# A change to a kernel

A Trainium2 kernel in raw Bass. Each change is traced through the code before it is run; then its result is given, and at the end why.

## The inputs

From the reference program:

~~~python
kernel_name = 'mk_conv_attn_hybrid_d4_conv_nchw256_r4_144818'
~~~

The reference program's inputs, by name, type and shape:

~~~text
x: float32 [8, 64, 16, 16]
L0_conv_Wg: float32 [32, 64]
L0_conv_bg: float32 [32]
L0_conv_Wt: float32 [32, 64]
L0_conv_bt: float32 [32]
L0_conv_Wp: float32 [32, 64]
L0_conv_bp: float32 [32]
L0_conv_Ww: float32 [64, 32]
L0_conv_bw: float32 [64]
L0_conv_gamma: float32 [64]
L0_conv_beta: float32 [64]
L1_conv_w3: float32 [64, 64, 3, 3]
L1_conv_w1: float32 [64, 64, 1, 1]
L1_conv_b11: float32 [64]
L1_conv_b12: float32 [64]
L1_conv_b13: float32 [64]
L1_conv_b21: float32 [64]
L1_conv_b22: float32 [64]
L1_conv_b23: float32 [64]
L1_conv_g1: float32 [64]
L1_conv_be1: float32 [64]
L1_conv_m1: float32 [64]
L1_conv_v1: float32 [64]
L1_conv_g2: float32 [64]
L1_conv_be2: float32 [64]
L1_conv_m2: float32 [64]
L1_conv_v2: float32 [64]
L1_conv_a1: float32 [64]
L1_conv_a2: float32 [64]
L2_attn_Wq: float32 [64, 512]
L2_attn_Wk: float32 [64, 512]
L2_attn_Wv: float32 [64, 512]
L2_attn_Wu: float32 [512, 64]
L2_attn_bu: float32 [64]
L2_ffn_gate_w: float32 [64, 8]
L2_ffn_gate_b: float32 [8]
L2_ffn_W1: float32 [8, 64, 128]
L2_ffn_b1: float32 [8, 128]
L2_ffn_W2: float32 [8, 128, 64]
L2_ffn_b2: float32 [8, 64]
L3_attn_W_Q: float32 [64, 64]
L3_attn_W_V: float32 [64, 64]
L3_attn_W_O: float32 [64, 64]
L3_ffn_gate_w: float32 [64, 16]
L3_ffn_gate_b: float32 [16]
L3_ffn_w1: float32 [16, 64, 128]
L3_ffn_w2: float32 [16, 64, 128]
L3_ffn_w3: float32 [16, 128, 64]
~~~

## The kernel

This version passes the check below. Parts that the changes do not touch are left out, as marked.

~~~python
from contextlib import ExitStack
import math
import numpy as np
import concourse.bass as bass
from concourse import mybir
F32 = mybir.dt.float32
F32R = mybir.dt.float32r
BF16 = mybir.dt.bfloat16
ALU = mybir.AluOpType
ACT = mybir.ActivationFunctionType
AX = mybir.AxisListType
P = 128
B, C, IMG = 8, 64, 16
N = IMG * IMG
G, J, U = 2, B // 2, N // P
TILES = B * U
TOK = B * N
IC = 32
POOLED = N // 4
HEADS = 8
EXP2, EXP3, HID = 8, 16, 128
CHUNK = 512
CHUNKS = TOK // CHUNK
CT = CHUNK // P
BLK = 32
NB = N // BLK
# ... lines 27 to 29 left out
EPS_BN, EPS_LN, EPS_VAR, EPS_L2 = 1e-5, 1e-5, 1e-6, 1e-8
PAIRS = G * HEADS // 2
NEWTON = (J - 1) * PAIRS
HIDDEN_SCORE = -30000.0
VECS = ["bpg_bt", "bw", "gamma", "beta", "b11", "b12", "b13", "b21", "b22", "b23",
        "g1", "be1", "m1", "v1", "g2", "be2", "m2", "v2", "a1", "a2"]
# ... lines 36 to 42 stand in the diff
    _at += _w
NCONST = _at
def newton_scales():
    low = (10 * C * np.finfo(np.float32).eps) ** 2 / C
    scales = []
    for _ in range(NEWTON):
        scale = 2.0 / (1.0 + max(low, 1e-2)) if low < 0.9 else 1.0
        scales.append(scale)
        low = min(scale * v * (2.0 - scale * v) for v in (low, 1.0))
    assert low > 1 - 1e-7
    return np.array(scales)
def constants():
    out = np.zeros((P, NCONST), np.float32)
    def put(name, a):
        at, w = CO[name]
        a = np.asarray(a, np.float32)
        out[:a.shape[0], at:at + w] = a.reshape(a.shape[0], w)
# ... lines 60 to 62 left out
    half = C // 2
# ... lines 64 to 73 left out
    onehot = (blk[:, None] == np.arange(NB)[None, :]).astype(np.float32)
    put("expand", onehot.T)
    haar = []
    for level in range(LEVELS):
        size = N // 2 ** level
        for k in range(2 ** level):
            v = np.zeros(N)
            v[k * size:k * size + size // 2] = 1 / math.sqrt(size // 2)
            v[k * size + size // 2:(k + 1) * size] = -1 / math.sqrt(size // 2)
            haar.append(v)
    haar = np.stack(haar, 1)
    def by_tile(a):
        return np.asarray(a, np.float32).reshape(U, P, -1).transpose(1, 0, 2)
    put("basis", by_tile(haar @ haar[::BLK].T))
    put("inblock", by_tile(onehot))
    put("own", by_tile(onehot))
    put("below", by_tile(np.arange(NB)[None, :] < blk[:, None]))
    count = np.zeros((N, 9), np.float32)
    count[:, :NB] = np.clip(tok[:, None] - BLK * np.arange(NB)[None, :], 0, BLK)
    count[:, NB] = 1
# ... lines 94 to 99 stand in the diff
    put("scale", by_tile(1.0 / np.sqrt(float(C)) / np.sqrt(tok + 1.0)))
    return out
def hybrid_kernel(nc, io, out):
    ctx = ExitStack()
    with ctx:
        def sb(name, shape, dt=F32):
            return ctx.enter_context(nc.sbuf_tensor(name, shape, dt))
        sems = {}
        def S(name):
            if name not in sems:
                sems[name] = ctx.enter_context(nc.semaphore(name))
            return sems[name]
        consts = sb("consts", [P, NCONST])
        vec = sb("vec", [P, len(VECS)])
        def con(name):
            at, w = CO[name]
            return consts[:, at:at + w]
        def v_(name):
            return vec[:, VI[name]:VI[name] + 1]
        ident = con("ident")
# ... lines 120 to 123 left out
        theta = theta_qk[0:IC, :].rearrange("p (b n) -> p b n", b=B)
        QK = theta_qk[:, :].rearrange("p (a t h c) -> p a t h c", a=2, t=TILES, h=2)
        probT_rot = sb("probT_rot", [P, TOK])
# ... lines 127 to 133 stand in the diff
        RN = f_both[:, :].rearrange("p a t (h c) -> p (a t h c)", h=2).rearrange(
            "p (t h a c) -> p t h a c", t=TILES, h=2, a=2)
        f_prob = sb("f_prob", [P, TILES, POOLED])
# ... lines 137 to 150 left out
        va, vb = va_vb[:, 0:J * N], va_vb[:, J * N:2 * J * N]
        prob = va_vb[:].rearrange("p (k u n) -> p k u n", k=4, u=U)
        r1 = sb("r1", [P, J * N])
        x2 = sb("x2", [P, J * N])
# ... lines 155 to 161 stand in the diff
        wkT, wvT = wkvT[:, 0], wkvT[:, 1]
        wu = sb("wu", [C, HEADS, C])
# ... lines 164 to 194 left out
        gb3 = sb("gb3", [P, EXP3])
        logit = sb("logit", [P, TILES, EXP3])
        top8 = sb("top8", [P, TILES, 8])
        gexp = w3n[:, TILES * EXP3:2 * TILES * EXP3].rearrange("p (t e) -> p t e", e=EXP3)
        gsel = w3n[:, 0:TILES * EXP3].rearrange("p (t e) -> p t e", e=EXP3)
        gates = sb("gates", [P, TILES, 2, C])
        gcol = sb("gcol", [P, 2, TILES])
        b2two = sb("b2two", [P, C])
        in2, in3 = sb("in2", [P, 2, HID + 1]), sb("in3", [P, 2, 2 * HID + 1])
        out2, out3 = sb("out2", [P, 2, C + 1]), sb("out3", [P, 2, C])
        wp1 = sb("wp1", [P, 2, 2, HID], F32R)
        wp2 = sb("wp2", [P, 2, 2, HID], F32R)
        pick = sb("pick", [P, 2, HID], F32R)
        gatesT = keys_gates
# ... lines 209 to 217 left out
        V3 = f_prob
# ... lines 219 to 224 left out
        t9 = sb("t9", [P, U, B, 9])
        s9 = sb("s9", [P, 8, U, B])
        dcol = sb("dcol", [P, TILES])
        n2 = sb("n2", [P, 3, TILES * 2])
# ... lines 229 to 236 stand in the diff
            return ps[:, a:b, :].rearrange("p a n -> p (a n)")
        def upto(eng, name, j, a_round, more):
# ... lines 239 to 241 left out
        def attention_steps(eng, step, in_loop=None):
# ... lines 243 to 251 left out
        qs = [(j, u, g) for j in range(J) for u in range(U) for g in range(G)]
        def step_of(eng, name):
            done = [0]
            def step(ins):
                done[0] += 1
                ins.then_inc(S(name), 1)
                eng.wait_ge(S(name), done[0])
# ... lines 259 to 261 left out
        def _(sp):
# ... lines 263 to 290 left out
            for which, experts, w_in, w_out, n in ((2, EXP2, in2, out2, 2), (3, EXP3, in3, out3, 3)):
                nm = f"f{which}_"
# ... lines 293 to 304 left out
        def ffn(gp, which):
            experts, w_in, parts = {2: (EXP2, in2, [wp1]), 3: (EXP3, in3, [wp1, wp2])}[which]
            nm = f"f{which}_"
            n = len(parts)
            with gp.Fori(0, experts // 2) as i:
                for e in range(2):
# ... lines 311 to 315 left out
                    for k, part in enumerate(parts):
# ... lines 317 to 319 left out
                        gp.tensor_tensor(part[:, e, 1, :], src, part[:, e, 0, :].bitcast(F32),
                                         ALU.subtract).then_inc(S(nm + "w_split"), 1)
# ... lines 322 to 336 left out
        def _(gp):
# ... lines 338 to 344 left out
            gp.memset(b2two[:], 0.0).then_inc(S("b2_zeroed"), 1)
            gp.memset(gates[:], 0.0).then_inc(S("gates_zeroed"), 1)
            gp.wait_ge(S("gate_loaded"), 64)
            for raw, parts in ((gw2, gw2p), (gw3, gw3p)):
                step(gp.tensor_copy(parts[:, 0, :], raw[:]))
                gp.tensor_tensor(parts[:, 1, :], raw[:], parts[:, 0, :].bitcast(F32),
                                 ALU.subtract).then_inc(S("gate_split"), 1)
            gp.wait_ge(S("bu_loaded"), 16)
            gp.wait_ge(S("ln_normalised"), TILES)
            for u in range(2):
                t8 = T[:, 8 * u:8 * u + 8, :]
                gp.tensor_tensor(t8, t8, bu[:].unsqueeze(1).broadcast_to([P, 8, C]),
                                 ALU.add).then_inc(S("t_biased"), 1)
            ffn(gp, 2)
# ... lines 359 to 366 stand in the diff
                               ACT.Copy).then_inc(S("ln_high"), 1)
        def gate_act(act, n):
            experts = (EXP2, EXP3)[n]
            act.wait_ge(S("gate_shifted"), n + 1)
            act.activation(gexp[:, :, 0:experts], logit[:, :, 0:experts],
# ... lines 372 to 378 stand in the diff
            upto(eng, "pv_done", j, PAIRS, PAIRS + n // 2 - 1)
            dst = pT[:, n % 4].rearrange("p u n -> p (u n)")
            src = ps[:, 3 + n % 2, :]
            if n % 2 == 0:
                eng.activation(dst, src, ACT.Copy).then_inc(S("pT_even"), 1)
            else:
                eng.tensor_copy(dst, src).then_inc(S("pT_odd"), 1)
        def attention_act(act):
            def key_high(j, k):
                upto(act, "k_projected", j, PAIRS, k + 1)
                upto(act, "scores_ready", j, 2 * PAIRS, 2 * k - 2)
                act.activation(KH[:, k % 2].rearrange("p h n -> p (h n)"), ps[:, 0, :],
                               ACT.Copy).then_inc(S("kh_ready"), 1)
            def exponentials(j, n):
                upto(act, "max_ready", j, 2 * PAIRS, n + 1)
                upto(act, "p_turned", j, 2 * PAIRS, n - 3)
                for u in range(U):
                    ins = act.activation(prob[:, n % 4, u, :], ps[:, 1 + n % 2, u * N:(u + 1) * N], ACT.Exp,
                                         bias=negmax[:, n % 4, u:u + 1], accum_out=rowsum[:, n % 4, u:u + 1])
                ins.then_inc(S("probs_ready"), 1)
            def value_copy(j, m, u):
                upto(act, "v_projected", j, G * U, U * m + u + 1)
                upto(act, "pv_done", j, PAIRS, PAIRS + 4 * m - 4)
                act.activation(vproj[:, m % 2, u, :], ps[:, 7, :], ACT.Copy).then_inc(S("v_ready"), 1)
            def out_copy(j, m):
                upto(act, "pv_done", j, PAIRS, PAIRS + 4 * m + 4)
                upto(act, "out_turned", j, G, G + m)
                act.activation(outT[:], ps[:, 5, 0:N], ACT.Copy).then_inc(S("outT_ready"), 1)
            def step(j, k, there):
                if there(k + 2):
                    key_high(j, k + 2)
                if there(k + 1):
                    exponentials(j, 2 * k + 2)
                if there(k):
                    transposed_copy(act, j, 2 * k)
                if k % 4 == 3 and there(k + 1):
                    value_copy(j, (k + 1) // 4, 0)
                if k % 4 == 0 and there(k):
                    value_copy(j, k // 4, 1)
                if there(k + 1):
                    exponentials(j, 2 * k + 3)
                if k % 4 == 0 and there(k - 1):
                    out_copy(j, k // 4 - 1)
            act.preload_act_table(ACT.Exp)
            attention_steps(act, step)
        @block.scalar
        def _(act):
            act.wait_ge(S("vec_loaded"), 16)
            for p in range(4):
                act.wait_ge(S("l0_projected"), p + 1)
                act.activation(theta[:, 2 * p:2 * p + 2, :].rearrange("p a n -> p (a n)"),
                               ps[2 * IC:3 * IC, p, :], ACT.Identity,
                               bias=vec[2 * IC:3 * IC, 0:1]).then_inc(S("theta_ready"), 1)
# ... lines 432 to 438 left out
            for d in range(2):
                act.activation(AH[:, :, d, :], ps[:, 7, :].rearrange("p (h c) -> p h c", c=C), ACT.Copy,
                               scale=1.0 / math.sqrt(C)).then_inc(S("fold_high"), 1)
            act.wait_ge(S("folded"), 2)
            act.activation(GH[:], ps[:, 6, :], ACT.Copy).then_inc(S("fold_high"), 1)
            act.wait_ge(S("f_shifted"), 1)
            act.activation(f_exp[:], f_sub[:], ACT.Exp).then_inc(S("f_exp_ready"), 1)
            for p in range(2):
                act.wait_ge(S("f_transposed"), p + 1)
                act.activation(probT[:, p * 512:(p + 1) * 512], ps[0:C, p, :],
                               ACT.Copy).then_inc(S("probT_act"), 1)
# ... lines 450 to 454 left out
            act.activation(col[:, 11:14], col[:, 8:11], ACT.Sqrt).then_inc(S("bn_std_ready"), 1)
# ... lines 456 to 465 left out
            act.activation(T[:, 0:8, :].rearrange("p t c -> p (t c)"), ps[:, 4, :],
                           ACT.Copy).then_inc(S("T_act"), 1)
            ln_act(act, 0)
            attention_act(act)
            ln_act(act, 1)
            gate_act(act, 0)
            act.sem_inc(S("f2_act"), 8)
            act.preload_act_table(ACT.Gelu)
            with act.Fori(0, EXP2 // 2) as i:
                for k in range(2 * CHUNKS):
                    e = k // CHUNKS
                    act.wait_ge(S("f2_h_ready"), i * 8 + (k + 1))
                    act.wait_ge(S("f2_hid_ready"), i * 8 + (8 + k - 1))
                    act.wait_ge(S(f"f2_out{e}"), i * 16 + 16)
                    act.activation(act_out[:, k % 2, :], ps[:, k % 2, :], ACT.Gelu,
                                   bias=out2[:, e, C:C + 1]).then_inc(S("f2_act"), 1)
            act.wait_ge(S("f2_out_chunk"), 8 + CHUNKS * EXP2)
            act.activation(sums[:, 0, :], ps[:, 6, :], ACT.Copy).then_inc(S("f2_sum_act"), 1)
            ln_act(act, 2)
            for q in range(0, TILES, 2):
                act.wait_ge(S("qkv_ready"), q // 2 + 1)
                z = ps[:, q // 2, 0:384].rearrange("p (g c) -> p g c", g=2)
                act.activation(QK[:, :, q:q + 2].rearrange("p a t h c -> p t a (h c)"),
                               z[:, :, 0:P].rearrange("p g (a c) -> p g a c", a=2),
                               ACT.Copy).then_inc(S("qk_evac"), 1)
                act.activation(V3[:, q:q + 2, :], z[:, :, P:192], ACT.Copy).then_inc(S("qk_evac"), 1)
# ... lines 492 to 496 left out
            act.activation(n2[:, 1, :], n2[:, 0, :], ACT.Sqrt).then_inc(S("norm_ready"), 1)
            act.wait_ge(S("qk8_ready"), 1)
            act.activation(q8[:], ps[0:C, 0, 0:64].rearrange("p (b n) -> p b n", n=NB),
                           ACT.Copy).then_inc(S("qk8_evac"), 1)
            act.activation(k8[:], ps[C:P, 0, 0:64].rearrange("p (b n) -> p b n", n=NB),
# ... lines 502 to 517 stand in the diff
            with act.Fori(0, EXP3 // 2) as i:
                for k in range(2 * CHUNKS):
                    act.wait_ge(S("f3_h_ready"), i * 8 + (k + 1))
                    act.wait_ge(S("f3_glu"), i * 8 + (8 + k - 1))
                    act.activation(act_out[:, k % 2, :], ps[:, k % 2, :],
                                   ACT.Silu).then_inc(S("f3_act"), 1)
            act.wait_ge(S("f3_out_chunk"), 8 + CHUNKS * EXP3)
            act.activation(yfin[:, 0:512], ps[:, 6, :], ACT.Copy).then_inc(S("out_ready"), 1)
        def ln_pe(pe, n):
# ... lines 527 to 548 stand in the diff
        def attention_pe(pe):
            def keys(j, k):
                upto(pe, "xcur_ready", j, G, k // 4 + 1)
# ... lines 552 to 617 left out
            def step(j, k, there):
                in_loop = not isinstance(j, int)
                if there(k + 1):
                    scores(j, 2 * k + 2)
                if there(k + 2):
                    keys(j, k + 2)
                if in_loop:
                    newton_a(j, k - 2)
                if there(k):
                    turn(j, 2 * k)
                if there(k + 1):
                    scores(j, 2 * k + 3)
                if k % 4 == 3 and there(k + 1):
                    value(j, (k + 1) // 4, 0)
                if k % 4 == 0 and there(k):
                    value(j, k // 4, 1)
                if k % 4 == 1 and there(k - 2):
                    turn_out(j, k // 4 - 1, there)
                if in_loop:
                    newton_b(j, k - 2)
                if there(k):
                    turn(j, 2 * k + 1)
                if there(k - 1):
                    products(j, k - 1)
            pe.wait_ge(S("fold_split"), 3)
            pe.wait_ge(S("nsx_ready"), 2)
# ... lines 644 to 650 stand in the diff
            left = {2: "f2_act", 3: "f3_glu"}[which]
            def hidden(i, k):
                e, c = (k // CHUNKS) % 2, k % CHUNKS
                if c == 0:
                    pe.wait_ge(S(nm + "w_split"), i * (2 * n) + (2 * n + n * (k // CHUNKS + 1)))
# ... lines 656 to 661 left out
                mm.then_inc(S(nm + "h_ready"), 1)
            def spread(i, k):
                e, c = (k // CHUNKS) % 2, k % CHUNKS
                chunk = slice(c * CHUNK, (c + 1) * CHUNK)
                pe.wait_ge(S(nm + "hid_ready"), i * 8 + (8 + k - 1))
                pe.matmul(ps[:, 4 + c % 2, :], pick[:, e, :], gatesT[:, chunk],
                          start=True, stop=True).then_inc(S(nm + "spread"), 1)
            def output(i, k):
                e, c = k // CHUNKS, k % CHUNKS
                if c == 0:
                    pe.wait_ge(S(nm + f"out{e}"), i * 16 + 16)
                pe.wait_ge(S(nm + "hid_ready"), i * 8 + (8 + k + 1))
                half = slice(C * (c % 2), C * (c % 2) + C)
                pe.matmul(ps[half, 6 + c // 2, :], w_out[:, e, 0:C], hid[:, c, :], start=False,
                          stop=False, skip_group_check=True).then_inc(S(nm + "out_chunk"), 1)
            def pairs(i, last):
                for k in range(0, 8, 2):
                    ahead = () if last and k == 6 else (k + 2, k + 3)
                    for kk in ahead:
                        hidden(i, kk)
                    output(i, k)
# ... lines 683 to 694 stand in the diff
        def l3_pe(pe):
            pe.wait_ge(S("qkvw_ready"), 6)
            for q in range(TILES):
                if q % 2 == 0:
                    pe.wait_ge(S("ln_low"), 12)
                for part in range(2):
                    mm = pe.matmul(ps[:, q // 2, (q % 2) * 192:(q % 2 + 1) * 192], XS[:, q * P:(q + 1) * P],
                                   qkvw[:, part, :], start=(part == 0), stop=(part == 1))
                if q % 2 == 1:
# ... lines 704 to 711 stand in the diff
                pe.matmul(ps[:, 6 + p, :], con("lower"), V3[:, 8 * p:8 * p + 8, :].rearrange("p t c -> p (t c)"),
                          start=True, stop=True).then_inc(S("prefix_ready"), 1)
            pe.wait_ge(S("rn_ready"), 2)
            for j in range(J):
# ... lines 716 to 728 left out
            for u in range(U):
                mm = pe.matmul(ps[:, 2, u * 64:(u + 1) * 64], con("expand")[0:NB, u * P:(u + 1) * P],
# ... lines 731 to 753 stand in the diff
                pe.matmul(ps[0:96, p, :], w0[h, :], x0[h, jj * 512:(jj + 1) * 512],
                          start=True, stop=True).then_inc(S("l0_projected"), 1)
# ... lines 756 to 825 left out
            attention_pe(pe)
            pe.wait_ge(S("nsx_ready"), NEWTON + 2)
# ... lines 828 to 840 stand in the diff
                    mm = pe.transpose(ps[:, b, t * P:(t + 1) * P], sums[:, b, t * P:(t + 1) * P], ident)
                mm.then_inc(S("f2_turned"), 1)
            ln_pe(pe, 2)
# ... lines 844 to 855 stand in the diff
            q2 = QK[:, 1].rearrange("p (j r) h c -> p j (r h c)", j=J)
            cos = con("cos").unsqueeze(1).broadcast_to([P, J, 256])
            def by_j(a):
                return a.rearrange("p (j r) -> p j r", j=J)
# ... lines 860 to 864 left out
            tt(r_1, m_a[:], m_b[:], ALU.subtract).then_inc(S("r1h_ready"), 1)
            dve.wait_ge(S("rope_pool"), 2)
            tt(r_2, m_c[:], m_d[:], ALU.add).then_inc(S("r2h_ready"), 1)
            dve.wait_ge(S("rsq_ready"), 2)
            step(tt(m_b[:], m_a[:], m_c[:], ALU.add))
            dve.tensor_reduce(n2[:, 0, :], m_b[:].rearrange("p (r c) -> p r c", c=32), AX.X,
                              ALU.add).then_inc(S("n2_ready"), 1)
            dve.wait_ge(S("norm_ready"), 1)
            step(ts(n2[:, 2, :], n2[:, 1, :], EPS_L2, None, ALU.add))
            step(dve.reciprocal(n2[:, 0, :], n2[:, 2, :]))
            for half in range(2):
# ... lines 876 to 881 stand in the diff
            step(dve.tensor_reduce(dcol[:], m_a[:].rearrange("p (t c) -> p t c", c=C), AX.X, ALU.add))
            def table(name):
                return con(name).rearrange("p (u n) -> p u n", u=U).unsqueeze(2).broadcast_to([P, U, B, 9])
# ... lines 885 to 903 left out
            for u in range(U):
                ins = ts(s9[:, 2, u], s9[:, 0, u], con("invn")[:, u:u + 1], EPS_VAR, ALU.mult, ALU.max)
                ins.then_inc(S("a_var_half"), 1)
# ... lines 907 to 913 left out
            tt(z9[:], z9[:], over(s9[:, 5]), ALU.subtract).then_inc(S("z_ready"), 1)
# ... lines 915 to 919 left out
            def blocks(name):
                return con(name).rearrange("p (u n) -> p u n", u=U).unsqueeze(2).broadcast_to([P, U, B, NB])
            tt(p8[:], e9[:, :, :, 0:NB], blocks("below"), ALU.mult).then_inc(S("p8_ready"), 1)
            for u in range(U):
                ins = dve.tensor_copy(of_u(pdia[:], u), e9[:, u, :, NB].rearrange("p (j g) -> p j g", g=G))
                step(ins)
            dve.nop().then_inc(S("pdia_ready"), 1)
            step(tt(t9[:, :, :, 0:NB], e9[:, :, :, 0:NB], blocks("own"), ALU.mult))
# ... lines 928 to 936 stand in the diff
            step(tt(ma, ps[:, 6:8, :].rearrange("p a (t c) -> p (a t) c", c=C),
# ... lines 938 to 944 stand in the diff
        def _(dve):
            step = step_of(dve, "dve_step")
            tt, ts, stt = dve.tensor_tensor, dve.tensor_scalar, dve.scalar_tensor_tensor
            for p in range(4):
                dve.wait_ge(S("l0_projected"), p + 1)
                ins = dve.tensor_reduce(pooled[:, 2 * p:2 * p + 2, :].rearrange("p b n -> p (b n)")
                                        .rearrange("p (r w) -> p r w", w=IMG // 2),
                                        ps[0:2 * IC, p, :].rearrange("p (r a w b) -> p r w a b", a=2, b=2, w=IMG // 2),
                                        AX.XY, ALU.max)
            step(ins)
            dve.wait_ge(S("vec_loaded"), 16)
            ts(pg[:], pooled[:], vec[0:2 * IC, 0:1], None, ALU.add).then_inc(S("pg_ready"), 1)
            dve.wait_ge(S("fold_high"), 3)
            for d in range(2):
                stt(AL[:, :, d, :], ps[:, 7, :].rearrange("p (h c) -> p h c", c=C), 1.0 / math.sqrt(C),
                    AH[:, :, d, :].bitcast(F32), ALU.mult, ALU.subtract).then_inc(S("fold_split"), 1)
            tt(GL[:], ps[:, 6, :], GH[:].bitcast(F32), ALU.subtract).then_inc(S("fold_split"), 1)
# ... lines 962 to 965 left out
            def wide(c, n=POOLED, t=TILES):
                return c.unsqueeze(2).broadcast_to([P, t, n])
            step(dve.tensor_reduce(f_col[:, 0, :], f, AX.X, ALU.max))
            tt(f_sub[:], f, wide(f_col[:, 0, :]), ALU.subtract).then_inc(S("f_shifted"), 1)
# ... lines 970 to 978 left out
            tt(f_prob[:], f_exp[:], wide(f_col[:, 2, :]), ALU.mult).then_inc(S("f_prob_ready"), 1)
            dve.wait_ge(S("ns_norm_done"), 1)
            step(dve.reciprocal(nsc[:, 1:2], ps[0:C, 7, C:C + 1]))
            ts(nsX[:, 1, :], nsAT[:, 0, :], nsc[:, 1:2], None, ALU.mult).then_inc(S("nsx_ready"), 1)
            ts(nsX[:, 0, :], nsA[:], nsc[:, 1:2], None, ALU.mult).then_inc(S("nsx_ready"), 1)
# ... lines 984 to 1013 left out
            ts(col[:, 8:9], ps[:, 6, 1:2], EPS_BN, None, ALU.add).then_inc(S("bn_var_ready"), 1)
# ... lines 1015 to 1020 left out
            for p in range(2):
                s = slice(p * 512, (p + 1) * 512)
                step(ts(va[:, s], wy[:, s], col[:, 28:29], col[:, 29:30], ALU.mult, ALU.add))
                tt(x1[:, s], va[:, s], x0[:, s], ALU.add).then_inc(S("x1_ready"), 1)
# ... lines 1025 to 1047 left out
            dve.tensor_copy(T[:, 8:16, :].rearrange("p t c -> p (t c)"), ps[:, 5, :]).then_inc(S("T_vec"), 1)
            dve.wait_ge(S("T_act"), 1)
            dve.wait_ge(S("T_vec"), 1)
            def layer_norm(n):
                for q in range(TILES):
# ... lines 1053 to 1069 stand in the diff
                    low = XS[C:P, p * 512:(p + 1) * 512]
                    tt(low, ps[C:P, p, :], low.bitcast(F32), ALU.subtract).then_inc(S("ln_low"), 1)
# ... lines 1072 to 1083 stand in the diff
                dve.wait_ge(S("gate_exp"), n + 1)
                step(tt(gs, ge, gs, ALU.mult))
                step(dve.tensor_reduce(gcol[:, 0, :], (ge, gs)[n], AX.X, ALU.add))
                step(dve.reciprocal(gcol[:, 1, :], gcol[:, 0, :]))
                dve.wait_ge(S("gates_zeroed"), 1)
                for d in range(2):
                    tt(gates[:, :, d, 0:experts], gs, wide(gcol[:, 1, :], experts),
                       ALU.mult).then_inc(S("gates_ready"), 1)
# ... lines 1092 to 1098 stand in the diff
                dve.wait_ge(S("ln_low"), 4)
                src = XS[:].bitcast(F32).rearrange("p (j u g n) -> p j u g n", j=J, u=U, g=G)
                at = j + m // 2
                at = slice(at, at + 1) if isinstance(at, int) else bass.ds(at, 1)
                dve.tensor_copy(xcur[:, m % 2, :].rearrange("p (u n) -> p u n", u=U).unsqueeze(1),
                                src[:, at, :, m % 2, :]).then_inc(S("xcur_ready"), 1)
            def key_low(j, k):
                upto(dve, "kh_ready", j, PAIRS, k + 1)
                tt(KL[:, k % 2].rearrange("p h n -> p (h n)"), ps[:, 0, :],
                   KH[:, k % 2].rearrange("p h n -> p (h n)").bitcast(F32),
                   ALU.subtract).then_inc(S("kl_ready"), 1)
# ... lines 1110 to 1115 left out
            def scale_eye(j, n):
                upto(dve, "probs_ready", j, 2 * PAIRS, n + 1)
                dve.reciprocal(rowinv[:, n % 4, :], rowsum[:, n % 4, :]).then_inc(S("rowinv_ready"), 1)
                upto(dve, "rowinv_ready", j, 2 * PAIRS, n + 1)
                upto(dve, "p_turned", j, 2 * PAIRS, n - 1)
                tt(scaled_eye[:, n % 2], ident.unsqueeze(1).broadcast_to([P, U, P]),
                   rowinv[:, n % 4, :].unsqueeze(2).broadcast_to([P, U, P]), ALU.mult).then_inc(S("eye_scaled"), 1)
            def add_out(j, m):
# ... lines 1124 to 1127 left out
                tt(t, t, ps[:, 7, 0:U * C].rearrange("p (u c) -> p u c", u=U).unsqueeze(1),
                   ALU.add).then_inc(S("stream_added"), 1)
# ... lines 1130 to 1134 left out
            def newton_y(j, s):
                ts(nsZ[:], ident[0:C, 0:C], nscoef[:, s, 1:2], None, ALU.mult).then_inc(S("nsz_ready"), 1)
# ... lines 1137 to 1164 left out
            dve.sem_inc(S("stream_added"), G)
# ... lines 1166 to 1170 left out
            tt(query_or_key(1, 1), raw, query_or_key(0, 1).bitcast(F32), ALU.subtract).then_inc(S("qkvw_ready"), 2)
            dve.wait_ge(S("stream_added"), G + G * J)
            layer_norm(1)
            gate(0)
            def weigh(which, src, i, k):
                nm = f"f{which}_"
                dve.wait_ge(S(nm + "spread"), i * 8 + (8 + k + 1))
                dve.wait_ge(S(nm + "out_chunk"), i * 8 + (8 + k - 3))
                tt(hid[:, k % 4, :], src[:, k % 2, :], ps[:, 4 + k % 2, :],
                   ALU.mult).then_inc(S(nm + "hid_ready"), 1)
            dve.sem_inc(S("f2_hid_ready"), 8)
            with dve.Fori(0, EXP2 // 2) as i:
                for k in range(2 * CHUNKS):
                    dve.wait_ge(S("f2_act"), i * 8 + (8 + k + 1))
                    weigh(2, act_out, i, k)
            dve.wait_ge(S("f2_out_chunk"), 8 + CHUNKS * EXP2)
            dve.tensor_copy(sums[:, 1, :], ps[:, 7, :]).then_inc(S("f2_sum_vec"), 1)
            for b in range(2):
                dve.wait_ge(S("f2_turned"), b + 1)
                t = T[:, 8 * b:8 * b + 8, :].rearrange("p (h i) c -> p i h c", h=2)
                step(tt(t, t, ps[:, b, :].rearrange("p (i h c) -> p i h c", i=4, h=2), ALU.add))
            layer_norm(2)
            l3_vector(dve, step, tt, ts, stt)
            layer_norm(3)
            gate(1)
            dve.sem_inc(S("f3_glu"), 8)
            dve.sem_inc(S("f3_hid_ready"), 8)
            with dve.Fori(0, EXP3 // 2) as i:
                for k in range(0, 2 * CHUNKS, 2):
                    for kk in (k, k + 1):
                        dve.wait_ge(S("f3_act"), i * 8 + (kk + 1))
                        dve.wait_ge(S("f3_hid_ready"), i * 8 + (8 + kk - 1))
                        tt(glu[:, kk % 2, :], ps[:, 2 + kk % 2, :], act_out[:, kk % 2, :],
                           ALU.mult).then_inc(S("f3_glu"), 1)
                    for kk in (k, k + 1):
                        dve.wait_ge(S("f3_glu"), i * 8 + (8 + kk + 1))
                        weigh(3, glu, i, kk)
            dve.wait_ge(S("f3_out_chunk"), 8 + CHUNKS * EXP3)
# ... lines 1209 to 1214 left out
        return np.concatenate([m, m], axis=0)
# ... lines 1216 to 1223 left out
        return np.concatenate([t, t], axis=2) if dup else t
    def twice_in(w):
        return np.concatenate([w, w], axis=1)
# ... lines 1227 to 1272 left out
~~~

## The check

Each version is built for the chip and then run in the instruction-level simulator with its race detector on. The run must end, and the outputs must be finite and agree with the reference within bounds. A version can fail by a data race, a semaphore race, a deadlock, NaN or inf, wrong values, a read of memory that it has not written, or a refusal by the build. The simulator fills memory that was never written with NaN and refuses most reads of bytes that still belong to an earlier tile.

## Change 1, to the kernel above

~~~diff
--- before.py
+++ after.py
@@ -36,7 +36,7 @@
 VI = {n: i for i, n in enumerate(VECS)}
 CONSTS = [("ident", P), ("halfavg", P), ("cos", 256), ("sin", 256), ("lower", P), ("expand", U * P),
           ("basis", U * NB), ("inblock", U * NB), ("own", U * NB), ("below", U * NB),
-          ("count", U * 9), ("mask", U * 9), ("invn", U), ("scale", U), ("fold", C), ("newton", 2 * NEWTON)]
+          ("count", U * 9), ("mask", U * 9), ("invn", U), ("scale", U), ("sameb", B), ("fold", C), ("newton", 2 * NEWTON)]
 CO, _at = {}, 0
 for _n, _w in CONSTS:
     CO[_n] = (_at, _w)
@@ -94,6 +94,7 @@
     put("count", by_tile(count))
     put("mask", by_tile(np.where(count > 0, 0.0, HIDDEN_SCORE)))
     put("invn", by_tile(1.0 / (tok + 1.0)))
+    put("sameb", p[:, None] // NB % B == np.arange(B)[None, :])
     put("fold", p[:, None] % C == np.arange(C)[None, :])
     f = newton_scales()
     put("newton", np.tile(np.stack([-f * f, 2 * f], axis=1).reshape(1, -1), (P, 1)))
@@ -127,7 +128,8 @@
         probT = probT_rot[0:C, :]
         R = probT_rot[:, :].rearrange("p (a t h c) -> p a t h c", a=2, t=TILES, h=2)
         pooled = sb("pooled", [2 * IC, B, POOLED])
-        pg = sb("pg", [2 * IC, B, POOLED])
+        pg_vsum = sb("pg_vsum", [P, B, C])
+        pg = pg_vsum[0:2 * IC]
         gw = sb("gw", [C, B, C])
         f_both = sb("f_both", [P, 2, TILES, POOLED])
         f_sub, f_exp = f_both[:, 0], f_both[:, 1]
@@ -155,7 +157,7 @@
         T = sb("T", [P, TILES, C])
         ln6 = sb("ln6", [P, TILES, 6])
         lnc = sb("lnc", [P, 8, TILES])
-        xn2 = sb("xn2", [P, TILES, 2, C])
+        xn = sb("xn", [P, TILES, C])
         XS = sb("XS", [P, TILES * P], F32R)
         wqT = sb("wqT", [C, HEADS, C])
         wkvT = sb("wkvT", [C, 2, HEADS, P])
@@ -229,8 +231,8 @@
         pown = sb("pown", [P, TILES])
         pdia = sb("pdia", [P, TILES])
         p8 = sb("p8", [P, U, B, NB])
-        p8T = wkvT[0:NB].rearrange("p a h n -> p (a h n)")
-        vsum = pg[0:NB]
+        p8T = sb("p8T", [P, P])
+        vsum = pg_vsum
         yfin = x2
         ps = ctx.enter_context(nc.psum_tensor("ps", [P, 8, 512], F32))
         def banks(a, b):
@@ -359,8 +361,6 @@
             l3_pool(gp)
             ffn(gp, 3)
         def ln_act(act, n):
-            act.wait_ge(S("ln_var"), n + 1)
-            act.activation(lnc[:, 6, :], lnc[:, 5, :], ACT.Sqrt).then_inc(S("ln_std"), 1)
             for p in range(4):
                 act.wait_ge(S("ln_transposed"), 4 * n + p + 1)
                 act.activation(XS[:, p * 512:(p + 1) * 512], ps[:, p, :],
@@ -372,7 +372,7 @@
                            ACT.Exp).then_inc(S("gate_exp"), 1)
             for p in range(4):
                 act.wait_ge(S("gates_transposed"), 4 * n + p + 1)
-                act.activation(gatesT[:, p * 512:(p + 1) * 512], ps[:, p, :],
+                act.activation(gatesT[:, p * 512:(p + 1) * 512], ps[:, 4 + p, :],
                                ACT.Copy).then_inc(S("gates_high"), 1)
         def transposed_copy(eng, j, n):
             upto(eng, "p_turned", j, 2 * PAIRS, n + 1)
@@ -502,16 +502,12 @@
                            ACT.Copy).then_inc(S("qk8_evac"), 1)
             act.wait_ge(S("F8_ready"), 1)
             act.activation(F8[:], ps[0:NB, 1, 0:64], ACT.Copy).then_inc(S("F8_evac"), 1)
-            act.wait_ge(S("vsum_ready"), 1)
-            act.activation(vsum[:].rearrange("p b c -> p (b c)"), ps[0:NB, 3, :], ACT.Copy).then_inc(S("vsum_evac"), 1)
             act.wait_ge(S("a_var_ready"), 1)
             act.activation(s9[:, 3], s9[:, 2], ACT.Sqrt).then_inc(S("a_std_ready"), 1)
             act.wait_ge(S("z_ready"), 1)
             act.activation(e9[:], z9[:], ACT.Exp).then_inc(S("e9_ready"), 1)
-            for p in range(2):
-                act.wait_ge(S("p8T_ready"), p + 1)
-                act.activation(p8T[:, p * 512:(p + 1) * 512], ps[0:NB, 4 + p, :],
-                               ACT.Copy).then_inc(S("p8T_act"), 1)
+            act.wait_ge(S("p8T_ready"), 1)
+            act.activation(p8T[:], ps[:, 4, 0:P], ACT.Copy).then_inc(S("p8T_evac"), 1)
             ln_act(act, 3)
             gate_act(act, 1)
             act.preload_act_table(ACT.Silu)
@@ -527,22 +523,24 @@
             for q in range(TILES):
                 pe.wait_ge(S("ln_normalised"), TILES * n + q + 1)
                 mm = pe.transpose(ps[:, q // 4, (q % 4) * P:(q % 4 + 1) * P],
-                                  xn2[:, q].rearrange("p d c -> p (d c)"), ident)
+                                  xn[:, q].unsqueeze(1).broadcast_to([P, 2, C]), ident)
                 if q % 4 == 3:
                     mm.then_inc(S("ln_transposed"), 1)
         def gate_pe(pe, n):
             experts, parts = ((EXP2, gw2p), (EXP3, gw3p))[n]
             pe.wait_ge(S("gate_split"), 2)
-            pe.wait_ge(S("ln_low"), 4 * (2 * n + 2))
             for q in range(TILES):
-                for part in range(2):
-                    mm = pe.matmul(ps[:, 4, q * experts:(q + 1) * experts], XS[:, q * P:(q + 1) * P],
-                                   parts[:, part, :], start=(part == 0), stop=(part == 1))
-            mm.then_inc(S("gate_logits"), 1)
+                if q % 4 == 0:
+                    pe.wait_ge(S("ln_low"), 4 * (2 * n + 1) + q // 4 + 1)
+                mm = pe.matmul(ps[:, 4 + q // 8, (q % 8) * 2 * experts:(q % 8 + 1) * 2 * experts],
+                               XS[:, q * P:(q + 1) * P], parts[:].rearrange("p a e -> p (a e)"),
+                               start=True, stop=True)
+                if q % 8 == 7:
+                    mm.then_inc(S("gate_logits"), 1)
         def gates_pe(pe, n):
             pe.wait_ge(S("gates_ready"), 2 * n + 2)
             for q in range(TILES):
-                mm = pe.transpose(ps[:, q // 4, (q % 4) * P:(q % 4 + 1) * P],
+                mm = pe.transpose(ps[:, 4 + q // 4, (q % 4) * P:(q % 4 + 1) * P],
                                   gates[:, q].rearrange("p d c -> p (d c)"), ident)
                 if q % 4 == 3:
                     mm.then_inc(S("gates_transposed"), 1)
@@ -644,7 +642,7 @@
             pe.sem_inc(S("pv_done"), PAIRS)
             pe.sem_inc(S("out_turned"), G)
             attention_steps(pe, step)
-        def ffn_pe(pe, which):
+        def ffn_pe(pe, which, start_sums):
             experts, parts, w_out = {2: (EXP2, [wp1], out2), 3: (EXP3, [wp1, wp2], out3)}[which]
             nm = f"f{which}_"
             n = len(parts) + 1
@@ -683,12 +681,14 @@
                     output(i, k + 1)
                     for kk in ahead:
                         spread(i, kk)
-            pe.wait_ge(S("gates_low"), 4 * (which - 1))
-            pe.sem_inc(S(nm + "spread"), 8)
             for k in range(2):
                 hidden(0, k)
+            gates_pe(pe, which - 2)
             for k in range(2):
+                pe.wait_ge(S("gates_low"), 4 * (which - 2) + k + 1)
                 spread(0, k)
+            pe.wait_ge(S("gates_low"), 4 * (which - 1))
+            start_sums()
             with pe.Fori(0, experts // 2 - 1) as i:
                 pairs(i, False)
             pairs(experts // 2 - 1, True)
@@ -704,8 +704,8 @@
                     mm.then_inc(S("qkv_ready"), 1)
             pe.wait_ge(S("qk_evac"), 16)
             for u in range(U):
-                mm = pe.matmul(ps[0:NB, 3, :], con("inblock")[:, u * NB:(u + 1) * NB],
-                               V3[:].rearrange("p (j u g) c -> p j u (g c)", j=J, u=U)[:, :, u, :],
+                blocks = con("inblock")[:, u * NB:(u + 1) * NB].unsqueeze(1).broadcast_to([P, U * B, NB])
+                mm = pe.matmul(ps[:, 3, :], blocks, V3[:].rearrange("p (j u g) c -> p j u (g c)", j=J, u=U)[:, :, u, :],
                                start=(u == 0), stop=(u == 1))
             mm.then_inc(S("vsum_ready"), 1)
             for p in range(2):
@@ -731,23 +731,18 @@
                                F8[:], start=True, stop=True)
             mm.then_inc(S("far_ready"), 1)
             pe.wait_ge(S("p8_ready"), 1)
-            for t in range(TILES):
-                u, b = t // B, t % B
-                bank = (4, 5, 0, 1)[t // 4]
-                mm = pe.transpose(ps[0:NB, bank, (t % 4) * P:(t % 4 + 1) * P], p8[:, u, b, :], ident)
-                if t % 4 == 3:
-                    mm.then_inc(S("p8T_ready"), 1)
-            pe.wait_ge(S("p8T_act"), 2)
-            pe.wait_ge(S("p8T_vec"), 2)
+            pe.transpose(ps[:, 4, 0:P], p8[:].rearrange("p u b n -> p (u b n)"), ident).then_inc(S("p8T_ready"), 1)
+            pe.wait_ge(S("p8T_evac"), 1)
             pe.wait_ge(S("vsum_evac"), 1)
-            for q, (j, u, g) in enumerate(qs):
-                t = u * B + 2 * j + g
-                mm = pe.matmul(ps[:, 4 + q // 8, (q % 8) * C:(q % 8 + 1) * C], p8T[:, t * P:(t + 1) * P],
-                               vsum[:, 2 * j + g, :], start=True, stop=True)
+            for u in range(U):
+                h = slice(C * u, C * u + C)
+                mm = pe.matmul(ps[:, u, :], p8T[h, :], vsum[h].rearrange("p b c -> p (b c)"), start=True, stop=True)
             mm.then_inc(S("yfar_ready"), 1)
         @block.tensor
         def _(pe):
             pe.wait_ge(S("l0_loaded"), 32)
+            pe.sem_inc(S("f2_spread"), 8)
+            pe.sem_inc(S("f3_spread"), 8)
             for p in range(4):
                 g, jj = p // 2, p % 2
                 h = slice(C * g, C * g + C)
@@ -828,13 +823,13 @@
             pe.matmul(ps[:, 6, 0:C], eyedup[:], nsX[:, 0, :], start=True, stop=True).then_inc(S("pinv_done"), 1)
             ln_pe(pe, 1)
             gate_pe(pe, 0)
-            gates_pe(pe, 0)
-            pe.wait_ge(S("gates_low"), 4)
-            pe.wait_ge(S("b2_loaded"), 32)
-            for c in range(CHUNKS):
-                pe.matmul(ps[C * (c % 2):C * (c % 2) + C, 6 + c // 2, :], b2two[:],
-                          gatesT[:, c * CHUNK:(c + 1) * CHUNK].bitcast(F32), start=True, stop=False, skip_group_check=True)
-            ffn_pe(pe, 2)
+            def start_with_biases():
+                pe.wait_ge(S("b2_loaded"), 32)
+                for c in range(CHUNKS):
+                    pe.matmul(ps[C * (c % 2):C * (c % 2) + C, 6 + c // 2, :], b2two[:],
+                              gatesT[:, c * CHUNK:(c + 1) * CHUNK].bitcast(F32), start=True, stop=False,
+                              skip_group_check=True)
+            ffn_pe(pe, 2, start_with_biases)
             for b, done in enumerate(("f2_sum_act", "f2_sum_vec")):
                 pe.wait_ge(S(done), 1)
                 for t in range(CT):
@@ -844,12 +839,12 @@
             l3_pe(pe)
             ln_pe(pe, 3)
             gate_pe(pe, 1)
-            for q in range(TILES):
-                c, t = q // CT, q % CT
-                pe.matmul(ps[C * (c % 2):C * (c % 2) + C, 6 + c // 2, t * P:(t + 1) * P], T[:, q, :], ident,
-                          start=(t == 0), stop=False, skip_group_check=True)
-            gates_pe(pe, 1)
-            ffn_pe(pe, 3)
+            def start_with_stream():
+                for q in range(TILES):
+                    c, t = q // CT, q % CT
+                    pe.matmul(ps[C * (c % 2):C * (c % 2) + C, 6 + c // 2, t * P:(t + 1) * P], T[:, q, :], ident,
+                              start=(t == 0), stop=False, skip_group_check=True)
+            ffn_pe(pe, 3, start_with_stream)
         def l3_vector(dve, step, tt, ts, stt):
             dve.wait_ge(S("qk_evac"), 16)
             q1 = QK[:, 0].rearrange("p (j r) h c -> p j (r h c)", j=J)
@@ -876,6 +871,9 @@
                 tt(RN[:, :, :, half, :].rearrange("p t h c -> p (t h) c"), R[:, half].rearrange("p t h c -> p (t h) c"),
                    n2[:, 0, :].unsqueeze(2).broadcast_to([P, 2 * TILES, 32]),
                    ALU.mult).then_inc(S("rn_ready"), 1)
+            dve.wait_ge(S("vsum_ready"), 1)
+            tt(vsum[:], ps[:, 3, :].rearrange("p (b c) -> p b c", c=C),
+               con("sameb").unsqueeze(2).broadcast_to([P, B, C]), ALU.mult).then_inc(S("vsum_evac"), 1)
             dve.wait_ge(S("rn_ready"), 2)
             step(tt(m_a[:].rearrange("p (t c) -> p t c", c=C), RN[:, :, 0].rearrange("p t a c -> p t (a c)"),
                     RN[:, :, 1].rearrange("p t a c -> p t (a c)"), ALU.mult))
@@ -928,9 +926,6 @@
             for u in range(U):
                 step(dve.tensor_reduce(of_u(pown[:], u), t9[:, u, :, 0:NB].rearrange("p (j g) n -> p j g n", g=G),
                                        AX.X, ALU.add))
-            for p in range(2, 4):
-                dve.wait_ge(S("p8T_ready"), p + 1)
-                dve.tensor_copy(p8T[:, p * 512:(p + 1) * 512], ps[0:NB, p - 2, :]).then_inc(S("p8T_vec"), 1)
             dve.wait_ge(S("prefix_ready"), 2)
             t = T[:].rearrange("p t c -> p (t c)")
             ma = m_a[:].rearrange("p (t c) -> p t c", c=C)
@@ -938,7 +933,10 @@
                     pown[:].unsqueeze(2).broadcast_to([P, TILES, C]), ALU.mult))
             step(tt(t, t, m_a[:], ALU.add))
             dve.wait_ge(S("yfar_ready"), 1)
-            step(tt(t, t, ps[:, 4:6, :].rearrange("p a n -> p (a n)"), ALU.add))
+            tu = T[:].rearrange("p (j u g) c -> p j u g c", j=J, u=U)
+            for u in range(U):
+                ins = tt(tu[:, :, u], tu[:, :, u], ps[:, u, :].rearrange("p (j g c) -> p j g c", j=J, g=G), ALU.add)
+            step(ins)
             dve.wait_ge(S("diag_done"), 1)
             step(tt(t, t, m_d[:], ALU.add))
         @block.vector
@@ -1053,17 +1051,16 @@
                     ins = dve.bn_stats(ln6[:, q, :], T[:, q, :])
                 step(ins)
                 me, mo = ln6[:, :, 1], ln6[:, :, 4]
-                step(tt(lnc[:, 0, :], me, mo, ALU.add))
+                tt(lnc[:, 0, :], me, mo, ALU.add)
+                tt(lnc[:, 2, :], ln6[:, :, 2], ln6[:, :, 5], ALU.add)
                 step(tt(lnc[:, 1, :], me, mo, ALU.subtract))
-                step(tt(lnc[:, 2, :], ln6[:, :, 2], ln6[:, :, 5], ALU.add))
                 step(tt(lnc[:, 3, :], lnc[:, 1, :], lnc[:, 1, :], ALU.mult))
                 step(stt(lnc[:, 4, :], lnc[:, 3, :], C / 4.0, lnc[:, 2, :], ALU.mult, ALU.add))
-                step(ts(lnc[:, 1, :], lnc[:, 0, :], 0.5, None, ALU.mult))
-                ts(lnc[:, 5, :], lnc[:, 4, :], 1.0 / C, EPS_LN, ALU.mult, ALU.add).then_inc(S("ln_var"), 1)
-                dve.wait_ge(S("ln_std"), n + 1)
-                step(dve.reciprocal(lnc[:, 7, :], lnc[:, 6, :]))
+                ts(lnc[:, 1, :], lnc[:, 0, :], 0.5, None, ALU.mult)
+                step(ts(lnc[:, 5, :], lnc[:, 4, :], 1.0 / C, EPS_LN, ALU.mult, ALU.add))
+                step(ts(lnc[:, 7, :], lnc[:, 5, :], -0.5, None, ALU.pow))
                 for q in range(TILES):
-                    ts(xn2[:, q], T[:, q, :].unsqueeze(1).broadcast_to([P, 2, C]), lnc[:, 1, q:q + 1],
+                    ts(xn[:, q], T[:, q, :], lnc[:, 1, q:q + 1],
                        lnc[:, 7, q:q + 1], ALU.subtract, ALU.mult).then_inc(S("ln_normalised"), 1)
                 for p in range(4):
                     dve.wait_ge(S("ln_high"), 4 * n + p + 1)
@@ -1072,12 +1069,15 @@
             def gate(n):
                 experts, gb = ((EXP2, gb2), (EXP3, gb3))[n]
                 dve.wait_ge(S("gate_loaded"), 64)
-                dve.wait_ge(S("gate_logits"), n + 1)
                 lg, ge, gs = logit[:, :, 0:experts], gexp[:, :, 0:experts], gsel[:, :, 0:experts]
-                step(tt(lg, ps[:, 4, 0:TILES * experts].rearrange("p (t e) -> p t e", e=experts),
-                        gb[:].unsqueeze(1).broadcast_to([P, TILES, experts]), ALU.add))
-                for q in range(TILES):
-                    ins = dve.max(top8[:, q, :], lg[:, q, :])
+                for half in range(2):
+                    dve.wait_ge(S("gate_logits"), 2 * n + half + 1)
+                    both = ps[:, 4 + half, 0:16 * experts].rearrange("p (t a e) -> p t a e", a=2, e=experts)
+                    lh = lg[:, 8 * half:8 * half + 8, :]
+                    step(tt(lh, both[:, :, 0, :], gb[:].unsqueeze(1).broadcast_to([P, 8, experts]), ALU.add))
+                    step(tt(lh, lh, both[:, :, 1, :], ALU.add))
+                    for q in range(8 * half, 8 * half + 8):
+                        ins = dve.max(top8[:, q, :], lg[:, q, :])
                 step(ins)
                 step(tt(gs, lg, wide(top8[:, :, 1], experts), ALU.is_ge))
                 tt(lg, lg, wide(top8[:, :, 0], experts), ALU.subtract).then_inc(S("gate_shifted"), 1)
@@ -1092,7 +1092,7 @@
                 for p in range(4):
                     dve.wait_ge(S("gates_high"), 4 * n + p + 1)
                     low = gatesT[C:P, p * 512:(p + 1) * 512]
-                    tt(low, ps[C:P, p, :], low.bitcast(F32), ALU.subtract).then_inc(S("gates_low"), 1)
+                    tt(low, ps[C:P, 4 + p, :], low.bitcast(F32), ALU.subtract).then_inc(S("gates_low"), 1)
             layer_norm(0)
             def tokens(j, m):
                 upto(dve, "scores_ready", j, 2 * PAIRS, 8 * m - 8)
~~~

### Trace

1. Hunks in order.
 - `CONSTS`/`put`: new `sameb`, width 8.
 - `pg_vsum` [128,8,64]: `pg` is its first 64 partitions, `vsum` is all of it.
 - `xn2` becomes `xn` [P,16,64]; `p8T` gets its own [128,128].
 - `ln_act`: Sqrt and `ln_var`/`ln_std` go.
 - `gate_act`: reads banks 4 to 7.
 - ACT level 3: `vsum` copy goes, one `p8T` copy from bank 4.
 - `ln_pe`: broadcast transpose. `gate_pe`: one matmul per tile, banks 4 and 5, `gate_logits` twice per gate. `gates_pe`: banks 4 to 7.
 - `ffn_pe`: `hidden` twice, then `gates_pe`, spreads, `start_sums`; spread credit moved to the PE start.
 - `l3_pe`: 128-row `vsum` in bank 3, one transpose, two products in banks 0 and 1.
 - DVE: `vsum` masking, `yfar` add by u, `layer_norm` with pow, `gate` by halves, `gates_low` from banks 4 to 7.

2. `sameb`: row p holds 1 where p//8 % 8 equals the column. With `blocks` broadcast to [P,16,8], row m = 64u+8b+n of bank 3 holds the sum of block n for all eight batches; the mask keeps batch b. `p8` flattened as (u b n) gives the same row order in `p8T`. For u=1, rows 64:128 of `p8T` (64x128) meet `vsum` rows 64:128 (64x512), giving bank 1 as [p, b c]. The add splits b=2j+g and lands in `tu[:, :, u]`, shape [P,4,2,64]. Values agree.

3. Who writes those bytes first? `vsum` is written whole by DVE on all 128 partitions, then `vsum_evac` rises to 1 and PE waits 1. `p8T` is written whole by ACT with `p8T_evac`, waited 1. `vsum_ready` comes from PE before its wait on `rn_ready`, so DVE's new wait closes no cycle. The mask has one PSUM input and one SBUF input, which VectorE allows. Removed `p8T_act`, `p8T_vec` and their waits went together.

4. Bank reuse in level 3: banks 0 and 1 take the products after `p8_ready`, which follows DVE's work on the far and score path; some of those lines (885 to 919) are left out. `ln_pe(3)` rewrites banks 0 to 3 only after `ln_normalised`, issued after DVE's `yfar` add under `step(ins)`. No conflict is visible.

5. `layer_norm`: are `lnc[:,0]` and `lnc[:,2]` covered without a step of their own? They precede `step(tt(lnc[:, 1, :]...))` on one queue, and the Trainium skill states VectorE's queue is strict FIFO; waiting for the third op's increment covers the earlier two. `lnc[:,1]` is rewritten after the stepped square has read it, and precedes the stepped `lnc[:,5]`. pow(-0.5) of var+eps is the reciprocal standard deviation. `xn` is rewritten only after `ln_high` of the previous norm, hence after the transposes. The broadcast operand repeats 64 values to 128 columns; the numbers equal the old duplicated tile.

6. `gate_pe` counts: n=0, q=0 waits `ln_low` 5, q=7 uses the wait for 6, q=15 the wait for 8. n=1 waits 13 to 16. Norms 1 and 3 raise exactly these. For E=16, q%8=7 ends at column 256, inside the bank. `start=True` clears bits, not neighbours' data. DVE half 0 waits `gate_logits` 2n+1 and reads bank 4 while PE writes bank 5: different banks. Summing the two halves restores the sum over parts. Sound.

7. `gates_pe` into banks 4 to 7: it waits `gates_ready` 2n+2, after DVE's logit reads. `spread(0,0)` writes bank 4 after `gates_low` 1 and `spread(0,1)` writes bank 5 after `gates_low` 2, so the reads of each of these banks are past. `start_sums` waits all of `gates_low` before banks 6 and 7. No collision there.

8. Now the new order in `ffn_pe(2)`: `hidden(0,0)`, `hidden(0,1)`, and only then `gates_pe(pe, 0)`. What must `hidden` wait for? Printed: `left = {2: "f2_act", 3: "f3_glu"}[which]`, and the wait on `w_split`, a Pool count; Pool's printed work before `ffn(gp, 2)` waits on no gate. The use of `left` lies in lines 656 to 661, left out. `left` is a semaphore name, and the printed uses show who frees banks 0 and 1: ACT's Gelu reading `ps[:, k % 2, :]` and raising `f2_act`.

9. Who gives `f2_act` its first counts? `act.sem_inc(S("f2_act"), 8)`, placed after `gate_act(act, 0)`. Inside that, ACT waits `gates_transposed` 1 to 4, raised only by `gates_pe`. So any wait of `hidden(0,0)` on `f2_act` above 0 has the cycle: PE waits for ACT's credit, ACT waits for PE's transposes, PE has them behind the wait.

10. Is the waited value above 0 at k=0? The companions use one form: `spread` waits `i * 8 + (8 + k - 1)`, ACT waits the same on `f2_hid_ready`, and `weigh` expects `f2_act` at 8+k+1. The credit of 8 has a purpose only if some wait would otherwise be negative; the printed `f2_act` wait (k+1) never is, so the credit points to `hidden` at k=0, needing 8+0-1=7. Before the change `gates_pe` ran first, so the credit always came. The exact line is not printed, so this is strong but not certain.

11. Same for `which` = 3: `dve.sem_inc(S("f3_glu"), 8)` follows `gate(1)`, which ends waiting `gates_high`, from ACT after `gates_transposed` 5, from `gates_pe(pe, 1)` now behind `hidden`. The diff did advance the spread credit to the PE start, but that credit is waited by DVE's `weigh`; the credits of `f2_act` and `f3_glu` stay where they were.

12. Space: `xn` gives back 4 KiB per partition, `p8T` takes 512 bytes, `sameb` 32. No growth.

13. Weighing: the arithmetic, bank and count changes close. The one remaining fault is the order of `hidden` before `gates_pe` against credits granted after the gates. If the hidden wait has the form of its siblings, PE stops at `hidden(0,0)` of the first expert layer with ACT at `gates_transposed` 1 and DVE at `gates_high` 1, on every schedule. The forecast is a hang; the residual doubt is a guard in lines 656 to 661.

Verdict before the run: it deadlocks (chance of passing: 20 in 100).

### Result

The version was refused by the build.

~~~text
AssertionError: matmul: the stationary operand (lhsT) lowers to [[1024, 128], [0, 2], [1, 64]], which must be a [K, M] pattern with exactly one free dimension (got 3 dims including the partition dim); slice or rearrange lhsT so its free dims merge (the compiler back end: "RHS AP can only have one free dimension")
  line 1268, in kernel: hybrid_kernel(nc, io, out)
  line 741, in hybrid_kernel: @block.tensor
  line 820, in _: ln_pe(pe, 0)
  line 525, in ln_pe: mm = pe.transpose(ps[:, q // 4, (q % 4) * P:(q % 4 + 1) * P],
~~~

## Trying a fix

The build stops in `ln_pe(pe, 0)`: in `pe.transpose` the data is the stationary operand. `xn[:, q].unsqueeze(1).broadcast_to([P, 2, C])` is the printed pattern: partition step 1024 = 16 x 64, a step of 0 counted 2, then 64 columns. Steps 0 and 1 cannot merge, so two free dimensions remain. The change set this off by replacing the duplicated `xn2`. `blocks`, with steps 0 and 1, is the same slip at the `vsum` matmul. A repair can supply each row half from a one-dimension operand: 64 columns of `xn` twice, and a constant holding the repeated block columns; this keeps the smaller `xn`. Steps 8 to 11 also likely hold: the `f2_act` and `f3_glu` credits come after the gates that `hidden` now precedes, so both move ahead.

~~~diff
--- before.py
+++ after.py
@@ -37,5 +37,6 @@
 CONSTS = [("ident", P), ("halfavg", P), ("cos", 256), ("sin", 256), ("lower", P), ("expand", U * P),
           ("basis", U * NB), ("inblock", U * NB), ("own", U * NB), ("below", U * NB),
-          ("count", U * 9), ("mask", U * 9), ("invn", U), ("scale", U), ("sameb", B), ("fold", C), ("newton", 2 * NEWTON)]
+          ("count", U * 9), ("mask", U * 9), ("invn", U), ("scale", U), ("sameb", B), ("inrows", U * P),
+          ("fold", C), ("newton", 2 * NEWTON)]
 CO, _at = {}, 0
 for _n, _w in CONSTS:
@@ -87,4 +88,5 @@
     put("basis", by_tile(haar @ haar[::BLK].T))
     put("inblock", by_tile(onehot))
+    put("inrows", by_tile(np.tile(onehot, (1, U * B))))
     put("own", by_tile(onehot))
     put("below", by_tile(np.arange(NB)[None, :] < blk[:, None]))
@@ -469,6 +471,6 @@
             attention_act(act)
             ln_act(act, 1)
+            act.sem_inc(S("f2_act"), 8)
             gate_act(act, 0)
-            act.sem_inc(S("f2_act"), 8)
             act.preload_act_table(ACT.Gelu)
             with act.Fori(0, EXP2 // 2) as i:
@@ -523,6 +525,7 @@
             for q in range(TILES):
                 pe.wait_ge(S("ln_normalised"), TILES * n + q + 1)
-                mm = pe.transpose(ps[:, q // 4, (q % 4) * P:(q % 4 + 1) * P],
-                                  xn[:, q].unsqueeze(1).broadcast_to([P, 2, C]), ident)
+                for d in range(2):
+                    mm = pe.matmul(ps[C * d:C * d + C, q // 4, (q % 4) * P:(q % 4 + 1) * P],
+                                   xn[:, q, :], ident, start=True, stop=True)
                 if q % 4 == 3:
                     mm.then_inc(S("ln_transposed"), 1)
@@ -705,5 +708,5 @@
             pe.wait_ge(S("qk_evac"), 16)
             for u in range(U):
-                blocks = con("inblock")[:, u * NB:(u + 1) * NB].unsqueeze(1).broadcast_to([P, U * B, NB])
+                blocks = con("inrows")[:, u * P:(u + 1) * P]
                 mm = pe.matmul(ps[:, 3, :], blocks, V3[:].rearrange("p (j u g) c -> p j u (g c)", j=J, u=U)[:, :, u, :],
                                start=(u == 0), stop=(u == 1))
@@ -1193,6 +1196,6 @@
             l3_vector(dve, step, tt, ts, stt)
             layer_norm(3)
+            dve.sem_inc(S("f3_glu"), 8)
             gate(1)
-            dve.sem_inc(S("f3_glu"), 8)
             dve.sem_inc(S("f3_hid_ready"), 8)
             with dve.Fori(0, EXP3 // 2) as i:
~~~

Both stationary operands now have one free dimension. The two 64-row outputs fill the same 128 rows, and `ln_transposed` still rises on the last matmul of each bank. `inrows` adds 1 KiB per partition against the 4 KiB that `xn` returned. The early credits are safe for banks 0 to 3, since `gate_pe` has waited for every `ln_low` of its norm. Remaining risks are left-out bank users around level 3 and the `pow` form, so a pass is likelier than not. Chance of passing: 73 in 100.

The patched version was refused by the build.

~~~text
DOES NOT COMPILE: (TensorScalarPtr: I-2724)Source Kernel "kernel:"File "kernel.py",line 1064 [INTERNAL_ERROR] [NCC_IXCG864] ISA check failed
 6# 0x000055CA638F559B in bin/walrus_driver
[cut]
~~~

### A second try, on top of the first

The first try's fault is gone: the code is now built past both stationary operands, and a fault they hid shows, an ISA check on a `TensorScalarPtr` at line 1064. The diff puts the first line of its `layer_norm` hunk at 1051 and the `pow` at 1061; the first patch added three lines above it, which gives 1064. So the refused instruction is `ts(lnc[:, 7, :], lnc[:, 5, :], -0.5, None, ALU.pow)`. The message, cut at its end, names no field, but the neighbouring `ts` lines with multiply and add are older forms that built before. The inverse root needs a form known to build: the Sqrt on ACT followed by DVE's reciprocal, with `ln_var` and `ln_std`. Another arrangement of `pow` might meet the same check, so only this line and its handshake return.

~~~diff
--- before.py
+++ after.py
@@ -364,4 +364,6 @@
             ffn(gp, 3)
         def ln_act(act, n):
+            act.wait_ge(S("ln_var"), n + 1)
+            act.activation(lnc[:, 6, :], lnc[:, 5, :], ACT.Sqrt).then_inc(S("ln_std"), 1)
             for p in range(4):
                 act.wait_ge(S("ln_transposed"), 4 * n + p + 1)
@@ -1061,6 +1063,7 @@
                 step(stt(lnc[:, 4, :], lnc[:, 3, :], C / 4.0, lnc[:, 2, :], ALU.mult, ALU.add))
                 ts(lnc[:, 1, :], lnc[:, 0, :], 0.5, None, ALU.mult)
-                step(ts(lnc[:, 5, :], lnc[:, 4, :], 1.0 / C, EPS_LN, ALU.mult, ALU.add))
-                step(ts(lnc[:, 7, :], lnc[:, 5, :], -0.5, None, ALU.pow))
+                ts(lnc[:, 5, :], lnc[:, 4, :], 1.0 / C, EPS_LN, ALU.mult, ALU.add).then_inc(S("ln_var"), 1)
+                dve.wait_ge(S("ln_std"), n + 1)
+                step(dve.reciprocal(lnc[:, 7, :], lnc[:, 6, :]))
                 for q in range(TILES):
                     ts(xn[:, q], T[:, q, :], lnc[:, 1, q:q + 1],
~~~

No `pow` remains in the printed code, and the restored Sqrt and reciprocal are the instructions of the version that passed. DVE raises `ln_var` once per norm and waits `ln_std` at n+1, and ACT does the reverse at the head of `ln_act`, before any wait on transposes, so no cycle forms. The un-stepped mean write precedes the `ln_var` increment on the same queue. What remains is that no simulation has yet run: a bank race or a hang may still show. Chance of passing: 77 in 100.

The patched version passed the check.

The run confirms the patched version as a whole in the simulator; it was not run on a chip. The patch cures both refusals. It gives up the DVE-only inverse root and the single transpose per tile: each tile now takes two fp32 matmuls against `ident`. No run tested the `f2_act` and `f3_glu` moves alone; they rest on lines 656 to 661, left out. `inblock` keeps no printed reader.

## Why change 1 failed

The deciding rule, one free dimension for the stationary operand, comes from the builder's message; that a transpose's data takes this place agrees with the Trainium skill's `out = in.T @ identity` beside `lhsT.T @ rhs`. Before the change, `xn2[:, q].rearrange("p d c -> p (d c)")` held two stored copies, which merge into one run of 128.

The second refusal is the compiler back end's ISA check on the `ts` with `ALU.pow`. Its shapes and its `None` are those of the `ts` with 0.5 and `ALU.mult` two lines above, so the operation is the likely ground; the message does not name it. The run without it passed, which places the fault on that line. It does not show which field was refused, nor whether `pow` in another place would be accepted. `ACT.Sqrt` and `reciprocal` had kept the line clear of this before.

On a chip. The build refuses this version, so no program exists and nothing reaches a chip.

The trace in hindsight. Step 5 went wrong: "The broadcast operand repeats 64 values to 128 columns; the numbers equal the old duplicated tile." It tested values only and took a stride-0 dimension to be as acceptable as stored copies. Step 2 did the same with `blocks`, and step 3 checked legality only for a VectorE operand. Step 13's "The one remaining fault is the order of `hidden` before `gates_pe`" was therefore false, and the verdict named a deadlock where the build refused the version.

Step 5 also accepted `ALU.pow` on arithmetic alone; the first try's run refused it.

The hang of steps 8 to 11 was never run. The patched version keeps `hidden` ahead of `gates_pe` and moves the `f2_act` and `f3_glu` credits before the gates, so it does not have the suspected cycle. Its pass fits the suspicion but does not prove it, since no run left the credits where they were.

To carry over. When a change replaces stored copies with `unsqueeze(...).broadcast_to(...)` in a matmul's stationary operand or a transpose's input, write out the lowered [step, count] list. If the free dimensions do not merge into one, this builder refuses the operand even though the values are right, unless the matmul uses `perf_mode=DoubleRow`. Treat an operation new to the kernel, such as `ALU.pow`, as a separate question of legality.
